# A change to a kernel

A Trainium2 kernel in raw Bass. Each change is traced through the code before it is run; then its result is given, and at the end why.

## The inputs

From the reference program:

~~~python
kernel_name = 'mk_hybrid_d2_jaxref_r8_68a1e7'
~~~

The reference program's inputs, by name, type and shape:

~~~text
L0_attn_a_x: float32 [2, 512, 256]
L0_attn_a_Wq: float32 [256, 2048]
L0_attn_a_Wk: float32 [256, 2048]
L0_attn_a_Wv: float32 [256, 2048]
L0_attn_a_Wo: float32 [2048, 256]
L0_attn_a_betas: float32 [1, 16, 1, 128]
L0_attn_b_Wq: float32 [256, 2048]
L0_attn_b_bq: float32 [2048]
L0_attn_b_Wk: float32 [256, 2048]
L0_attn_b_bk: float32 [2048]
L0_attn_b_Wv: float32 [256, 2048]
L0_attn_b_bv: float32 [2048]
L0_attn_b_Wo: float32 [2048, 256]
L0_attn_b_bo: float32 [256]
L0_ffn_gate_w: float32 [8, 256]
L0_ffn_shared_gate_w: float32 [1, 256]
L0_ffn_shared_gate_up_w: float32 [1408, 256]
L0_ffn_shared_down_w: float32 [256, 704]
L0_ffn_w13: float32 [8, 352, 256]
L0_ffn_w2: float32 [8, 256, 176]
L1_attn_a_Wq: float32 [256, 256]
L1_attn_a_bq: float32 [256]
L1_attn_a_Wk: float32 [64, 256]
L1_attn_a_bk: float32 [64]
L1_attn_a_Wv: float32 [64, 256]
L1_attn_a_bv: float32 [64]
L1_attn_a_Wo: float32 [256, 256]
L1_attn_a_bo: float32 [256]
L1_attn_b_Wq: float32 [256, 256]
L1_attn_b_Wk: float32 [256, 64]
L1_attn_b_Wv: float32 [256, 64]
L1_attn_b_Wout: float32 [256, 256]
L1_ffn_gate_w: float32 [8, 256]
L1_ffn_w1: float32 [8, 256, 352]
L1_ffn_w2: float32 [8, 176, 256]
L1_ffn_sw1: float32 [176, 256]
L1_ffn_sw2: float32 [176, 256]
L1_ffn_sw3: float32 [256, 176]
~~~

## The kernel

This version passes the check below. Parts that the changes do not touch are left out, as marked.

~~~python
from contextlib import ExitStack
import concourse.bass as bass
from concourse import mybir
ALU = mybir.AluOpType
ACT = mybir.ActivationFunctionType
AX = mybir.AxisListType
F32 = mybir.dt.float32
F32R = mybir.dt.float32r
BF16 = mybir.dt.bfloat16
U32 = mybir.dt.uint32
I32 = mybir.dt.int32
P = 128
B, S, D = 2, 512, 256
# ... lines 14 to 21 left out
N_EXP, TOP_K, INTER = 8, 2, 176
# ... lines 23 to 25 left out
TILES = (TOK * TOP_K + N_EXP * (P - 1)) // P
# ... lines 27 to 48 left out
        self.engine, self.sem, self.n = engine, sem, 0
# ... lines 50 to 58 left out
def keep_busy(pe, res, bank, n):
    for _ in range(n):
        pe.matmul(bank, res.zeros[:, 0:P], res.zeros[:], start=True, stop=True, skip_group_check=True)
# ... lines 62 to 77 left out
        self.res = res
# ... lines 79 to 105 left out
class Norm:
    def __init__(self, nc, ctx, sem, name, res, banks, xn=None, by_segment=False, measured="",
                 by_run=False):
        sb = lambda what, shape: ctx.enter_context(nc.sbuf_tensor(f"{name}_{what}", shape, F32))
        self.res, self.banks, self.by_segment, self.measured, self.by_run = res, banks, by_segment, measured, by_run
# ... lines 111 to 123 left out
    def normalise(self, dve):
        x, res = self.res.x, self.res
        for h in range(NHALF):
            if self.measured != "both":
                dve.wait_ge(self.of.rstd_done, h + 1)
            elif h == 1:
                dve.wait_ge(self.of.rstd_done, 1)
            for t in range(h * TB, (h + 1) * TB):
                dve.tensor_scalar(self.xn[:, t, :], x[:, t, :], res.moments[:, t, 0:1], res.rstd[:, t:t + 1],
                                  ALU.subtract, ALU.mult).then_inc(self.normed, 1)
# ... lines 134 to 179 left out
def ffn_stage(nc, name, res, shared, experts, gate_w, routing, scratch, owner_is_gated, renormalise, measured, out, held_hi=None):
# ... lines 181 to 184 left out
    with ExitStack() as ctx:
        sem = ctx.enter_context(Semaphores(nc, name))
        sb = lambda what, shape, dt=F32: ctx.enter_context(nc.sbuf_tensor(f"{name}_{what}", shape, dt))
# ... lines 188 to 190 left out
        banks = [ctx.enter_context(nc.psum_tensor(f"{name}_bank{i}", [P, HALF], F32)) for i in range(8)]
# ... lines 192 to 228 left out
        before = sb("before", [P, 2, N_EXP, N_EXP])
# ... lines 230 to 257 left out
        acc_ready, acc_read, y_added = sem("acc_ready"), sem("acc_read"), sem("y_added")
# ... lines 259 to 274 left out
        def final(engine, n):
            engine.wait_ge(acc_read, (4 if early else 0) + n + 1)
# ... lines 277 to 338 left out
        def _(pe):
            def fill(bank, column, n, half):
                at = slice(half * HALF, (half + 1) * HALF)
                for c in range(DC):
                    w = slice(column + c * P, column + (c + 1) * P)
                    last = product(pe, bank[:], (w_hi[:, n % 3, w], w_lo[:, n % 3, w]),
                                   (res.xh[:, c, at], res.xl[:, c, at]), c == 0, c == DC - 1)
                return last
            def up(n, half):
# ... lines 348 to 352 left out
                fill(gate_bank[half], SH_GATE, n, half).then_inc(gate_ready, 1)
# ... lines 354 to 357 left out
                fill(up_bank[half], SH_UP, n, half).then_inc(up_ready, 1)
            def up_last(half):
                pe.wait_ge(raw_lo_done, n_shared)
                fill(last_bank[half], SH_GATE, n_shared - 1, half).then_inc(gate_ready, 1)
# ... lines 362 to 456 left out
            def turn_h(i):
                pe.wait_ge(h_e_done, i + 1)
                if i < 2 and early:
                    pe.wait_ge(acc_read, i + 1)
# ... lines 461 to 466 left out
            def expert_down(i):
                pe.wait_ge(he_lo_done, i + 1)
                if i < 2 and early:
                    pe.wait_ge(acc_read, i + 3)
# ... lines 471 to 477 left out
            def find_owners(i):
                some = min(4, TILES - i)
# ... lines 480 to 534 left out
        def _(act):
# ... lines 536 to 554 left out
            act.activation(probs[:], shifted[:], ACT.Exp).then_inc(exp_done, 1)
            if owner_is_gated:
                act.activation(gate_exp[:], logits[:, :, N_EXP], ACT.Exp, scale=-1.0).then_inc(exp_done, 1)
            def shared_run(some):
                for n in some:
# ... lines 560 to 636 left out
        def _(dve):
# ... lines 638 to 659 left out
            norm.normalise(dve)
# ... lines 661 to 732 left out
            def shared_run(some):
                for n in some:
# ... lines 735 to 740 left out
            def add_shared(b, run):
# ... lines 742 to 757 left out
                last.then_inc(acc_read, 1)
            def add_tiles(n):
                dve.wait_ge(y_back[n], 16 * TOP_K)
                if early:
                    dve.wait_ge(acc_read, n + 1)
# ... lines 763 to 793 left out
            def diagonal(half):
                some = slice(half * TB, (half + 1) * TB)
                dve.tensor_tensor(weight_diagonal[:, some, :], res.ident[:].unsqueeze(1).broadcast_to([P, TB, P]), spread(token_w[:, some, 1], P),
# ... lines 797 to 870 left out
HEADS, DH = 16, 128
# ... lines 872 to 877 left out
def wide_stage(nc, name, res, t, by_run):
    scale = 1.0 / DH ** 0.5
    with ExitStack() as ctx:
        sem = ctx.enter_context(Semaphores(nc, name))
        sb = lambda what, shape, dt=F32: ctx.enter_context(nc.sbuf_tensor(f"{name}_{what}", shape, dt))
        banks = [ctx.enter_context(nc.psum_tensor(f"{name}_bank{i}", [P, HALF], F32)) for i in range(8)]
        acc, s_bank, t_bank, o_bank, fill_bank = banks[:2], banks[2:4], banks[4:6], banks[6], banks[7]
        ring = (*s_bank, *t_bank)
# ... lines 886 to 909 left out
        k_ready, v_ready, q_ready = sem("k_ready"), sem("v_ready"), sem("q_ready")
        k_done, v_done, q_done = sem("k_done"), sem("v_done"), sem("q_done")
        scores_ready, max_done, exp_done, inverse_done, probs_done = (
            sem("scores_ready"), sem("max_done"), sem("exp_done"), sem("inverse_done"), sem("probs_done"))
# ... lines 914 to 927 stand in the diff
            return t_bank[(3 * h + u) % 2]
        def units(engine, unit):
            with engine.Fori(0, GROUPS - 1) as i:
                for b in range(B):
# ... lines 932 to 982 left out
        def _(pool):
            norm.gpsimd(pool)
            def split(i, some):
                for p in some:
# ... lines 987 to 989 left out
                    pool.tensor_tensor(w_hi[:, p, :], w_raw[:, p, :], res.zero[:].broadcast_to([P, DC * WIDE]),
# ... lines 991 to 994 left out
            def move_q(i):
                pool.wait_ge(scores_ready, 3 * B * GROUP * i)
                pool.wait_ge(q_done, Q_FILLS * (i + 1))
                pool.tensor_tensor(q[:, 1, :], q_next[:], res.zero[:].broadcast_to([P, GROUP * S]),
# ... lines 999 to 1005 left out
            pool.tensor_tensor(res.x[:], res.x[:], bo[:].unsqueeze(1).broadcast_to([P, NT, D]), ALU.add).then_inc(bo_added, 1)
# ... lines 1007 to 1020 left out
        def _(pe):
            keep_busy(pe, res, acc[0][:], 7)
            norm.tensor(pe)
            keep_busy(pe, res, acc[0][:], 7)
# ... lines 1025 to 1028 left out
            def fill(i, b, kind, f, bank):
# ... lines 1030 to 1053 left out
            def next_fills(fills):
                for i, b, kind, f in fills:
                    U = B * i + b
                    if f:
                        read, n = {"k": (k_done, 4 * U + f), "q": (q_done, Q_FILLS * i + f), "v": (v_done, 4 * U + f)}[kind]
                    elif kind == "v":
                        read, n = k_done, 4 * U + 4
                    elif kind == "k" and b == 0:
                        read, n = q_done, Q_FILLS * (i + 1)
# ... lines 1063 to 1065 left out
                    fill(i, b, kind, f, fill_bank)
            def scores(b, h, n, u):
                if u == 2:
                    pe.wait_ge(exp_done, 4 * n + 2)
                for r in UNIT_ROWS[u]:
                    to = score_bank(h, r)
                    pe.matmul(to, q[:, b, h * S + r * P:h * S + (r + 1) * P], k[:, b, h, 0:(r + 1) * P],
                              start=r == UNIT_ROWS[u][0], stop=False, skip_group_check=True)
                    last = pe.matmul(to[:, r * P:(r + 1) * P], res.ident_bf[:], res.causal[:],
                                     start=False, stop=True, skip_group_check=True)
                last.then_inc(scores_ready, 1)
# ... lines 1077 to 1085 left out
            def attend(b, h, n):
                pe.wait_ge(probs_t_done, 3 * n + 3)
                for j in range(TB):
                    last = pe.matmul(o_bank[:, j * P:S], v[:, b, j, h * DH:(h + 1) * DH], probs_t[:, j, j * P:S],
                                     start=j == 0, stop=j == TB - 1, skip_group_check=True)
                last.then_inc(o_ready, 1)
            def project_out(h, n):
                pe.wait_ge(o_lo_done, n + 1)
                for j in range(TB):
                    at = slice(j * P, (j + 1) * P)
                    last = product(pe, acc[j // 2][:, j % 2 * D:(j % 2 + 1) * D], (o_hi[:, at], o_lo[:, at]),
                                   (w_hi[:, 2, h * D:(h + 1) * D], w_lo[:, 2, h * D:(h + 1) * D]), h == 0 and j % 2 == 0,
                                   h == GROUP - 1)
                last.then_inc(out_done, 1)
            def unit(i, b, more):
                U = B * i + b
                for h in range(GROUP):
# ... lines 1103 to 1106 left out
                    if h and not more:
                        keep_busy(pe, res, fill_bank[:], 4)
# ... lines 1109 to 1112 left out
                    if follows:
                        pe.wait_ge(exp_done, 4 * n + 3)
                        scores(*head_after, 0)
                    else:
                        keep_busy(pe, res, fill_bank[:], 8)
                    turn(h, n, 2)
                    if follows:
                        pe.wait_ge(exp_done, 4 * n + 4)
                        scores(*head_after, 1)
# ... lines 1122 to 1124 left out
                    if h and not more:
                        project_out(h - 1, n - 1)
                    attend(b, h, n)
                    next_fills(fills[1])
                    if follows:
                        scores(*head_after, 2)
                    next_fills(fills[2])
                    if h == 0:
                        pe.wait_ge(acc_read, signals(2 * U))
                        pe.wait_ge(w_split[2], i + 1)
                    if not follows:
                        keep_busy(pe, res, fill_bank[:], 4)
                    if more or h + 1 == GROUP:
                        project_out(h, n)
                    next_fills(fills[3])
            evacuated = {"k": k_done, "q": q_done, "v": v_done}
            for g, (kind, f) in enumerate(FIRST_FILLS):
                if g == 2:
                    pe.wait_ge(norm.lo_done, norm.ready(1))
                if kind == "q" and f in (0, Q_FILLS // 2):
                    pe.wait_ge(wq_split, 1 if f == 0 else 2)
# ... lines 1146 to 1156 stand in the diff
        @block.scalar
        def _(act):
            def high_q(a):
                act.wait_ge(wq_loaded[a], 16)
# ... lines 1161 to 1171 left out
            def exponentials(h, n, u):
                for r in UNIT_ROWS[u]:
                    act.wait_ge(max_done, 4 * n + max(r, 1) + 1)
                    act.activation(probs[:, h % 2, r, 0:(r + 1) * P], score_bank(h, r), ACT.Exp,
# ... lines 1176 to 1183 left out
            def unit(i, b, more):
                U = B * i + b
                for h in range(GROUP):
# ... lines 1187 to 1189 left out
                    def next_fills(fills):
                        for i1, b1, kind, f in fills:
                            if kind == "k":
                                if f == 0:
                                    act.wait_ge(bk_loaded, 16 * i1 + 16)
                                k_evacuated(B * i1 + b1, b1, f, fill_bank)
# ... lines 1196 to 1204 left out
                    act.activation(o_hi[:], o_bank[:], ACT.Copy).then_inc(o_hi_done, 1)
                    next_fills(fills[1])
                    if follows:
                        exponentials(*after, 2)
                    next_fills(fills[2] + fills[3])
            act.wait_ge(bk_loaded, 16)
            for f in range(GROUP):
# ... lines 1212 to 1217 stand in the diff
            units(act, unit)
        @block.vector
        def _(dve):
            for one in (acc_read,):
                dve.sem_inc(one, 1)
            norm.statistics(dve)
            norm.normalise(dve)
# ... lines 1225 to 1237 left out
            def evacuated(i, b, kind, f, bank):
                if kind == "q":
                    dve.wait_ge(q_ready, Q_FILLS * i + f + 1)
                    subs = slice(2 * f, 2 * f + 2)
                    for b1, to in ((0, q[:, 0, :]), (1, q_next[:])):
                        last = dve.scalar_tensor_tensor(
                            to.rearrange("p (t s) -> p s t", s=HEADS)[:, subs, :],
                            bank[:].rearrange("p (s b t) -> p s b t", s=2, b=B)[:, :, b1, :], scale,
                            spread(bq[:, subs], P), ALU.mult, ALU.add)
                    last.then_inc(q_done, 1)
                if kind == "v":
                    if f == 0:
                        dve.wait_ge(bv_loaded, 16 * i + 16)
                    dve.wait_ge(v_ready, TB * (B * i + b) + f + 1)
                    dve.tensor_tensor(v[:, b, f, :], bank[:], bv[:], ALU.add).then_inc(v_done, 1)
            def row_max(h, n, u):
                dve.wait_ge(scores_ready, 3 * n + u + 1)
                for r in UNIT_ROWS[u]:
                    dve.tensor_reduce(neg_max[:, 4 * h + r:4 * h + r + 1], score_bank(h, r), AX.X, ALU.max,
                                      negate=True).then_inc(max_done, 1)
            def normalise(h, n, u):
                for r in UNIT_ROWS[u]:
                    one = row_sum[:, 4 * h + r:4 * h + r + 1]
                    dve.wait_ge(exp_done, 4 * n + r + 1)
                    dve.reciprocal(one, one).then_inc(inverse_done, 1)
                    dve.wait_ge(inverse_done, 4 * n + r + 1)
                    mine = probs[:, h % 2, r, 0:(r + 1) * P]
                    dve.tensor_scalar(mine, mine, one, None, ALU.mult).then_inc(probs_done, 1)
            def measure(half, rows_final):
                dve.wait_ge(acc_read, rows_final)
# ... lines 1268 to 1270 left out
            def add_to_stream(U, b):
                dve.wait_ge(out_done, GROUP * (U + 1))
                for a in range(2):
                    two = res.x[:, b * TB + 2 * a:b * TB + 2 * a + 2, :]
                    dve.tensor_tensor(two, acc[a][:].rearrange("p (t d) -> p t d", d=D), two, ALU.add).then_inc(acc_read, 1)
            def unit(i, b, more):
                U = B * i + b
                for h in range(GROUP):
# ... lines 1279 to 1281 left out
                    def next_fills(fills):
                        for one in fills:
                            evacuated(*one, fill_bank)
                    if follows:
                        row_max(*after, 0)
                        row_max(*after, 1)
                        normalise(*after, 0)
                        normalise(*after, 1)
                    next_fills(fills[0])
                    dve.wait_ge(o_hi_done, n + 1)
                    dve.tensor_tensor(o_lo[:], o_bank[:], f32(o_hi[:]), ALU.subtract).then_inc(o_lo_done, 1)
                    next_fills(fills[1])
                    if follows:
                        row_max(*after, 2)
                        normalise(*after, 2)
                    next_fills(fills[2] + fills[3])
                    if not more and h == 1:
                        measure(0, signals(2 * U))
# ... lines 1300 to 1309 stand in the diff
Q_HEADS, KV_HEADS, HD = 16, 4, 16
PER_KV = Q_HEADS // KV_HEADS
SLOT = P // KV_HEADS
GQ_COLS = DC * P + D
GK_COLS = 2 * DC * P
WHOLE = 2 * P
def causal_gqa_stage(nc, name, res, t, held_hi):
    RING = 4
    with ExitStack() as ctx:
        sem = ctx.enter_context(Semaphores(nc, name))
        sb = lambda what, shape, dt=F32: ctx.enter_context(nc.sbuf_tensor(f"{name}_{what}", shape, dt))
# ... lines 1321 to 1339 left out
        o_raw, inverse, o = sb("o_raw", [P, S]), sb("inverse", [P, S]), sb("o", [P, S])
# ... lines 1341 to 1359 left out
        UNITS = B * PER_KV
# ... lines 1361 to 1368 left out
        def ring_order():
            both = lambda kind, U, n, some=(0, 1): [(kind, U, n, h) for h in some]
# ... lines 1371 to 1375 left out
            for U in range(UNITS):
                ahead = U + 1 < UNITS
                for x in range(PAIR_STEPS):
                    j, p = divmod(x, 2)
                    if ahead:
                        order.append(("natural", U + 1, TB - 1 - j, p))
                    order.append(("scores", U, j, 1 - p))
                    if x == 1:
                        order += [("q", U + 2)] * (U + 2 < UNITS)
                    if x == 5 and not ahead:
                        order += [("out", n) for n in outs_in(U)]
                order.append(("att", U))
                if ahead:
# ... lines 1389 to 1395 left out
        def single(*step):
            return held(*step)[:, 0, :]
# ... lines 1398 to 1401 left out
        def read(step):
# ... lines 1403 to 1411 left out
            if kind == "scores":
                return exp_done, scores_count(*at)
            if kind in ("q", "shift", "att"):
                return {"q": q_rotated, "shift": q_shift_done, "att": o_copied}[kind], at[0] + 1
# ... lines 1416 to 1442 left out
        def _(pe):
            keep_busy(pe, res, single("q", 0), 7)
            norm.tensor(pe)
            keep_busy(pe, res, single("q", 0), 3)
# ... lines 1447 to 1466 left out
            def project_q(U):
# ... lines 1468 to 1470 left out
                for n in range(DC):
                    last = product(pe, single("q", U), pair(w_hi, w_lo, c, slice(n * P, (n + 1) * P)),
# ... lines 1473 to 1490 left out
            def shift_queries(U):
                take("shift", U)
                to = single("shift", U)
                if U == 0:
                    keep_busy(pe, res, to, 9)
# ... lines 1496 to 1513 left out
            def step(U, x):
# ... lines 1515 to 1518 left out
                for_exp = take("scores", U, j, 1 - p)
# ... lines 1520 to 1538 left out
            def scores(U, j):
                to = {h: take("scores", U, j, h) for h in (1, 0)}
                queries_shifted(U, j)
                for part in range(2):
                    for g in range(KV_HEADS):
                        scores_of(U, j, g, part, to[g // 2])
                for g in (2, 3, 0, 1):
                    last = mask_scores(g, to[g // 2])
                    if g % 2:
                        last.then_inc(scores_ready, 1)
            def attend(U, j):
                b = U // PER_KV
                pe.wait_ge(exp_done, scores_count(U, j, 0))
                if j == 0:
                    take("att", U)
                    pe.wait_ge(v_done, b + 1)
                for g in range(KV_HEADS):
                    last = pe.matmul(single("att", U)[slot(g), j * P:S], v[:, b * TB + j, slot(g)], exps[j][:, g, :],
                                     start=j == 0, stop=j == TB - 1, skip_group_check=True)
                last.then_inc(attended, 1)
            def project_out(n):
                to = take("out", n)
                pe.wait_ge(o_lo_done, OUTS[n][-1] + 1)
                pe.wait_ge(wo_split, 1)
                for U in OUTS[n]:
                    for j in range(TB):
                        last = product(pe, to[:, j // 2, j % 2 * D:(j % 2 + 1) * D],
                                       pair(o_hi, o_lo, U % 3, slice(j * P, (j + 1) * P)),
                                       (w_hi[:, U % PER_KV, wo], w_lo[:, U % PER_KV, wo]),
                                       U == OUTS[n][0] and j % 2 == 0, U == OUTS[n][-1])
                last.then_inc(out_ready, 1)
# ... lines 1570 to 1580 left out
            for U in range(UNITS):
                ahead = U + 1 < UNITS
                for j in range(TB):
                    if ahead:
                        step(U, 2 * j)
                        step(U, 2 * j + 1)
                    else:
                        scores(U, j)
                    if j == 0 and U + 2 < UNITS:
                        project_q(U + 2)
                    if j == 2 and not ahead:
                        for n in outs_in(U):
                            project_out(n)
                attend(U, 0)
                attend(U, 1)
                if ahead:
# ... lines 1597 to 1599 left out
                if ahead:
                    for n in outs_in(U):
                        project_out(n)
            keep_busy(pe, res, held("att", UNITS - 1)[:, 1, :], 20)
            project_out(len(OUTS) - 1)
            keep_busy(pe, res, held("att", UNITS - 1)[:, 1, :], 9)
        @block.scalar
        def _(act):
# ... lines 1608 to 1619 left out
            def shifted(U):
# ... lines 1621 to 1623 left out
                act.activation(q_shift[:, U % 2, :], single("shift", U), ACT.Copy).then_inc(q_shift_done, 1)
            def exponentials(U, j, h):
# ... lines 1626 to 1628 left out
                act.activation(exps[j][:, 2 * h:2 * h + 2, :], held("scores", U, j, h)[:, :, 0:S - j * P], ACT.Exp).then_inc(exp_done, 1)
            def copy_o(U):
# ... lines 1631 to 1633 left out
                act.activation(o_raw[:], single("att", U), ACT.Copy).then_inc(o_copied, 1)
# ... lines 1635 to 1639 left out
            act.activation(warm[:], res.zero[:], ACT.Exp)
# ... lines 1641 to 1655 left out
            for U in range(UNITS):
                if U:
                    copy_o(U - 1)
                for j in range(TB):
                    exponentials(U, j, 1)
# ... lines 1661 to 1667 stand in the diff
            high_o(UNITS - 1)
        @block.vector
        def _(dve):
            def norm_low(n):
# ... lines 1672 to 1692 left out
            def rotate_q(U):
# ... lines 1694 to 1697 left out
                dve.scalar_tensor_tensor(q[:], single("q", U), bq[:, c:c + 1], turn_q[:], ALU.add, ALU.mult).then_inc(q_rotated, 1)
# ... lines 1699 to 1704 left out
            def row_max(U, r, h):
                dve.wait_ge(nat_ready, natural_count(U, r, h))
                if U:
                    dve.wait_ge(shift_lo, U)
                dve.tensor_reduce(neg_max[:, r, 2 * h:2 * h + 2], held("natural", U, r, h)[:, :, 0:(r + 1) * P],
                                  AX.X, ALU.max, negate=True).then_inc(max_done, 1)
# ... lines 1711 to 1721 left out
            def scale_o(U):
                if U + 1 < UNITS:
                    dve.wait_ge(o_copied, U + 1)
                    attended_values = o_raw[:]
                else:
                    dve.wait_ge(attended, TB * UNITS)
                    attended_values = single("att", U)
# ... lines 1729 to 1734 stand in the diff
                dve.reciprocal(by_query_inverse[:], by_query[:].rearrange("p (b r) -> p b r", r=SLOT)[:, :, HD]).then_inc(sums_inverted, 1)
                dve.wait_ge(sums_inverted, U + 1)
                if U:
                    dve.wait_ge(o_scaled, U)
                dve.transpose(inverse[:], by_query_inverse[:].unsqueeze(2).broadcast_to([P, S // SLOT, SLOT])).then_inc(inverse_done, 1)
                dve.wait_ge(inverse_done, U + 1)
                if U:
                    dve.wait_ge(o_lo_done, U)
                dve.tensor_tensor(o[:], inverse[:], attended_values, ALU.mult).then_inc(o_scaled, 1)
            def low_o(U):
                dve.wait_ge(o_hi_done, U + 1)
                dve.tensor_tensor(o_lo[:, U % 3, :], o[:], f32(o_hi[:, U % 3, :]), ALU.subtract).then_inc(o_lo_done, 1)
            def add_to_stream(n):
                b = OUTS[n][0] // PER_KV
                mine = res.x[:, b * TB:(b + 1) * TB, :]
                dve.wait_ge(out_ready, n + 1)
                if n:
                    dve.wait_ge(out_added, n)
                dve.tensor_tensor(mine, held("out", n)[:].rearrange("p a (t d) -> p (a t) d", d=D), mine,
                                  ALU.add).then_inc(out_added, 1)
# ... lines 1755 to 1760 left out
            norm.normalise(dve)
# ... lines 1762 to 1774 left out
            for r in (3, 2, 1, 0):
                row_max(0, r, 0)
                row_max(0, r, 1)
# ... lines 1778 to 1784 left out
            low_k(1)
            shift_k(1)
            for U in range(UNITS):
                ahead = U + 1 < UNITS
# ... lines 1789 to 1816 stand in the diff
RMS_EPS = 1e-6
FILLS = PER_KV + 1
def rms_gqa_stage(nc, name, res, t):
    with ExitStack() as ctx:
        sem = ctx.enter_context(Semaphores(nc, name))
        sb = lambda what, shape, dt=F32: ctx.enter_context(nc.sbuf_tensor(f"{name}_{what}", shape, dt))
        banks = [ctx.enter_context(nc.psum_tensor(f"{name}_bank{i}", [P, HALF], F32)) for i in range(8)]
        acc, s_bank, o_banks, sum_bank = banks[:2], banks[2:6], banks[6:8], banks[7]
        norm = Norm(nc, ctx, sem, f"{name}_ln", res, [b[:] for b in s_bank], measured="first")
# ... lines 1826 to 1849 left out
        exp_of_zero = sb("exp_of_zero", [P, 1])
# ... lines 1851 to 1861 left out
        k_stacked, q_stacked, exp_first = sem("k_stacked"), sem("q_stacked"), sem("exp_first")
# ... lines 1863 to 1865 left out
        o_hi_done, o_lo_done, out_done, acc_read = sem("o_hi_done"), sem("o_lo_done"), sem("out_done"), sem("acc_read")
# ... lines 1867 to 1869 left out
        UNITS = B * PER_KV
# ... lines 1871 to 1881 left out
        def _(sp):
# ... lines 1883 to 1906 left out
            for G in range(1, UNITS):
# ... lines 1908 to 1930 left out
        def _(pe):
            keep_busy(pe, res, sum_bank[:], 7)
            norm.tensor(pe)
            keep_busy(pe, res, sum_bank[:], 3)
# ... lines 1935 to 1940 left out
            def fill(m):
                b, f = fills[m]
                release(ring(m))
                if m < 2:
                    pe.wait_ge(norm.lo_done, norm.ready(0))
                    pe.wait_ge(*((kv_split, 1) if m == 0 else (wq_split, 1)))
                if 2 <= m < 4:
                    pe.wait_ge(norm.lo_done, m + 1)
                if m == FILLS:
                    pe.wait_ge(norm.lo_done, norm.ready(1))
                for c in range(DC):
                    at = slice(c * P, (c + 1) * P)
                    w = pair(w_hi, w_lo, f, at) if f < PER_KV else pair(kv_hi, kv_lo, slice((2 * c + 1) * P, (2 * c + 2) * P))
                    last = product(pe, s_bank[ring(m) % 4][:], w, pair(res.xh, res.xl, c, batch(b)), c == 0, c == DC - 1)
                last.then_inc(fill_ready, 1)
# ... lines 1956 to 1984 left out
            for m in range(FILLS):
                fill(m)
# ... lines 1987 to 1990 left out
            fill(FILLS)
            fill(FILLS + 1)
            sum_squares(FILLS)
            release(SPREAD_AT)
            spread_rms(0, s_bank[SPREAD_AT % 4])
            for m in range(FILLS + 2, len(fills)):
                fill(m)
# ... lines 1998 to 2000 left out
            def scores(s, h):
                G, j = divmod(s, TB)
                b = G // PER_KV
                if s:
                    pe.wait_ge(exp_done, 4 * (s - 1) + 2 * h + 2)
                keys = slice(b * S + j * P, b * S + (j + 1) * P)
                if G == 0:
                    if j == 0:
                        pe.wait_ge(q_split, 1)
                        pe.wait_ge(k_lo_done, 1)
                    for part in (k_hi, k_lo):
                        for g in (2 * h, 2 * h + 1):
                            last = pe.matmul(s_bank[g][:], part[slot(g), keys], q_both[slot(g), 0, :],
                                             start=part is k_hi, stop=part is k_lo, skip_group_check=True)
                            if part is k_lo:
                                last.then_inc(scores_ready, 1)
                    return
                if j == 0:
                    pe.wait_ge(q_stacked, STACK * G)
                    pe.wait_ge(k_stacked, STACK * (b + 1))
                for i in range(2):
                    pe.matmul(s_bank[2 * h + i][:], k_rows[two_slots(i), h, keys], q_rows[two_slots(i), G % Q_RING, h, :],
                              start=True, stop=True, skip_group_check=True).then_inc(scores_ready, 1)
# ... lines 2024 to 2037 left out
                last.then_inc(o_ready, 1)
            def project_out(G, j):
                b, c = divmod(G, PER_KV)
                if j == 0:
# ... lines 2042 to 2049 stand in the diff
                        wo, c == 0 and j % 2 == 0, True).then_inc(out_done, 1)
            pe.wait_ge(fill_copied, len(fills))
            pe.wait_ge(rms_applied, 1)
            for G in range(UNITS):
# ... lines 2054 to 2076 stand in the diff
        @block.scalar
        def _(act):
            def norm_high(k):
                h, c = divmod(k, DC)
# ... lines 2081 to 2093 left out
            for m, (b, f) in enumerate(fills):
# ... lines 2095 to 2097 left out
                act.activation(qk[:, f, batch(b)], s_bank[ring(m) % 4][:], ACT.Copy).then_inc(fill_copied, 1)
# ... lines 2099 to 2104 left out
            act.activation(exp_of_zero[:], res.zero[:], ACT.Exp).then_inc(exp_first, 1)
            for s in range(TB * UNITS):
# ... lines 2107 to 2112 left out
                for g in range(KV_HEADS):
                    act.wait_ge(scores_ready, 4 * s + g + 1)
                    act.activation(exps[:, s % 2, g, :], s_bank[g][:], ACT.Exp,
                                   scale=rms[:, b, 1, j:j + 1]).then_inc(exp_done, 1)
        @block.vector
        def _(dve):
# ... lines 2119 to 2124 left out
            norm.normalise(dve)
# ... lines 2126 to 2180 left out
            def invert(G):
                o_bank = o_banks[G % 2]
# ... lines 2183 to 2185 left out
                dve.transpose(by_query, o_bank[:]).then_inc(sums_turned, 1)
# ... lines 2187 to 2194 left out
            def divide(G):
# ... lines 2196 to 2200 left out
                dve.tensor_tensor(o, inverse, o_banks[G % 2][:], ALU.mult).then_inc(o_done, 1)
                dve.wait_ge(o_done, G + 1)
                if G >= 2:
                    dve.wait_ge(out_done, TB * (G - 1))
# ... lines 2205 to 2212 stand in the diff
            def measure(half, rows_final):
                dve.wait_ge(acc_read, rows_final)
                for t in range(half * TB, (half + 1) * TB):
                    following.stats(dve, t)
# ... lines 2217 to 2221 left out
            apply_rms(0, s_bank[SPREAD_AT % 4])
# ... lines 2223 to 2228 left out
            rotate(0, 1)
            split_q(1)
            for G in range(UNITS):
                if G:
# ... lines 2233 to 2244 stand in the diff
            divide(UNITS - 1)
            add_to_stream(1)
            measure(1, 4)
SEG = 64
# ... lines 2249 to 2255 left out
def recurrent_stage(nc, name, res, t):
    scale = 1.0 / DH ** 0.5
    with ExitStack() as ctx:
        sem = ctx.enter_context(Semaphores(nc, name))
        sb = lambda what, shape, dt=F32: ctx.enter_context(nc.sbuf_tensor(f"{name}_{what}", shape, dt))
# ... lines 2261 to 2281 left out
        att = v[:].rearrange("p s n -> p (s n)").rearrange("p (c t) -> p c t", c=HEADS)
# ... lines 2283 to 2323 left out
        def att_of(h, half):
            return att.rearrange("p c (a k h) -> p a k h c", a=2, h=GROUP)[:, half, :, h, :]
# ... lines 2326 to 2368 left out
        def _(pool):
# ... lines 2370 to 2375 left out
            def split(slot, n, done):
                pool.wait_ge(w_loaded[slot], 16 * n)
                pool.tensor_tensor(w_hi[:, slot, :], w_raw[:, slot, :], res.zero[:].broadcast_to([P, DC * WIDE]),
# ... lines 2379 to 2401 left out
        def _(pe):
# ... lines 2403 to 2407 left out
            keep_busy(pe, res, memory_bank[0][:, 0, :], 10)
            pe.wait_ge(norm.lo_done, norm.ready(1))
            pe.wait_ge(mask_step, 3)
            def fill(m, slot, bank, ready):
                h, half = divmod(m, 2)
                for c in range(DC):
                    w = slice(c * WIDE + h * DH, c * WIDE + (h + 1) * DH)
                    last = product(pe, bank[:], (w_hi[:, slot, w], w_lo[:, slot, w]),
                                   (res.xh[:, c, half_at(half)], res.xl[:, c, half_at(half)]), c == 0, c == DC - 1)
                last.then_inc(ready, 1)
            def k_fill(G, m):
# ... lines 2419 to 2422 left out
                fill(m, K_SLOT, work[m % 2], k_ready)
# ... lines 2424 to 2435 left out
            def job(G, x, first):
# ... lines 2437 to 2445 left out
                if kind == "q":
                    if m == 0:
                        pe.wait_ge(w_split[Q_SLOT], G + 1)
                    fill(m, Q_SLOT, work[x % 4], q_ready)
# ... lines 2450 to 2477 left out
            def scores(G, h):
                if h:
                    pe.wait_ge(exp_done, SEGS * (GROUP * G + h))
                for j in range(PAIRS):
                    for b in range(B):
                        to = slice(j * P + b * SEG, j * P + (b + 1) * SEG)
                        for side in range(2):
                            n = SEGS * h + 2 * j + side
                            pe.matmul(work[0][rows(side), to], segments(q[:])[:, n, b, :], segments(k[:])[:, n, b, :],
                                      start=j == 0 and b == 0, stop=False, skip_group_check=True)
                pe.matmul(work[0][:], res.ident_bf[:], seg_mask[:].unsqueeze(1).broadcast_to([P, SEGS, SEG]),
                          start=False, stop=True, skip_group_check=True).then_inc(scores_ready, 1)
# ... lines 2490 to 2512 left out
            def project_out(G, i):
                pe.wait_ge(w_split[O_SLOT + i], G + 1)
                pe.wait_ge(o_lo_done, o_parts * G + i + 1)
                for n in range(GROUP):
                    c, w = i * GROUP + n, slice(n * D, (n + 1) * D)
                    for a in range(2):
                        at = slice(a * P, (a + 1) * P)
                        last = product(pe, memory_bank[a][:, 0, 0:D], (o_hi[:, c, at], o_lo[:, c, at]),
                                       (w_hi[:, O_SLOT + i, w], w_lo[:, O_SLOT + i, w]), c == 0, c == HEADS - 1)
                last.then_inc(out_done, 1)
            def scan(G, more):
                if G == 0:
                    keep_busy(pe, res, memory_bank[0][:, 0, :], 3)
                pe.wait_ge(kq_read, 2 * CHAINS * (G + 1))
                pe.wait_ge(v_done, SEGS * (G + 1))
                scores(G, 0)
# ... lines 2529 to 2531 left out
                for seg in range(SEGS):
# ... lines 2533 to 2540 left out
                    if G == 0 and seg == 0:
                        keep_busy(pe, res, memory_bank[0][:, 0, :], 4)
# ... lines 2543 to 2545 left out
                    if odd and h + 1 < GROUP:
                        scores(G, h + 1)
# ... lines 2548 to 2553 left out
            def group(G, more):
                scan(G, more)
                pe.wait_ge(read_done, 2 * (SEGS - 1) * (G + 1))
                if not more:
                    keep_busy(pe, res, work[0][:], 5)
# ... lines 2559 to 2568 left out
                if not more:
                    keep_busy(pe, res, work[0][:], 11)
                for i in range(o_parts):
                    project_out(G, i)
# ... lines 2573 to 2582 left out
            keep_busy(pe, res, work[0][:], 6)
        @block.scalar
        def _(act):
# ... lines 2586 to 2593 left out
            act.activation(gate[:], gate[:], ACT.Exp, scale=-1.0).then_inc(gate_step, 1)
# ... lines 2595 to 2600 left out
            def exponentials(G, h, some):
                if 0 in some:
# ... lines 2603 to 2638 left out
            def high_part(G, i):
                act.activation(part_of(o_hi, i), part_of(att, i), ACT.Copy).then_inc(o_hi_done, 1)
# ... lines 2641 to 2689 left out
        def _(dve):
# ... lines 2691 to 2720 left out
            def deltas(G, seg, u):
                last_one = seg == SEGS - 1
                dve.wait_ge(retrieved_ready, step(G, seg, u))
                some = slice(1, 2) if last_one else slice(0, 2)
                dve.reciprocal(inverse[:, u, some, :], retrieved[u][:, some, :, DH]).then_inc(inverse_done, 1)
# ... lines 2726 to 2747 left out
            def normalise(G, h):
                dve.wait_ge(exp_done, SEGS * (GROUP * G + h + 1))
                dve.reciprocal(row_sum[:, h % 2, :], row_sum[:, h % 2, :]).then_inc(sum_inverse, 1)
                dve.wait_ge(sum_inverse, GROUP * G + h + 1)
                dve.tensor_tensor(probs[:, h % 2, :, :], probs[:, h % 2, :, :], spread(row_sum[:, h % 2, :], SEG),
                                  ALU.mult).then_inc(probs_done, 1)
# ... lines 2754 to 2827 left out
class ExpertSplit:
    def __init__(self, nc, ctx, sem, name, res, experts, parts, columns):
        sb = lambda what, dt: ctx.enter_context(nc.sbuf_tensor(f"{name}_{what}", [P, columns], dt))
        self.res, self.experts, self.parts, self.columns = res, experts, parts, columns
# ... lines 2832 to 2834 left out
    def piece(self, pool, n, expert, at, first=False):
# ... lines 2836 to 2842 left out
        for h in range(2):
            some = slice(h * half, (h + 1) * half)
            pool.tensor_tensor(self.hi[:, some], f32(self.lo[:, some]), self.res.zero[:].broadcast_to([P, half]), ALU.add).then_inc(self.hi_done, 1)
        for h in range(2):
            some = slice(h * half, (h + 1) * half)
            pool.wait_ge(self.hi_done, 2 * n + h + 1)
            pool.tensor_tensor(self.lo[:, some], f32(self.lo[:, some]), f32(self.hi[:, some]), ALU.subtract).then_inc(self.lo_done, 1)
# ... lines 2850 to 2856 left out
        sb = lambda what, shape, dt=F32: ctx.enter_context(nc.sbuf_tensor(what, shape, dt))
# ... lines 2858 to 2863 left out
        self.zero = sb("zero", [P, 1])
# ... lines 2865 to 2867 left out
def load_stage(nc, res, x, consts):
    with ExitStack() as ctx:
        sem = ctx.enter_context(Semaphores(nc, "start"))
# ... lines 2871 to 2886 left out
        def _(pool):
            pool.wait_ge(made, 1)
            pool.memset(res.causal[:], 0.0).then_inc(made, 1)
            pool.memset(res.zero[:], 0.0).then_inc(made, 1)
# ... lines 2891 to 2895 left out
def build_program(nc, t, out, stages=STAGES):
    with ExitStack() as ctx:
        res = Residual(nc, ctx)
        t = {**t, "x_mid": nc.dram_tensor("x_mid", (SEG, SEGS // 2, 2, B, D), F32, kind="Internal").ap()}
        for n in range(2):
            t[f"experts{n}_parts"] = [nc.dram_tensor(f"experts{n}_{part}", (N_EXP, P, EXP_COLS), F32, kind="Internal").ap()
# ... lines 2902 to 2953 left out
def routing_layout(np):
    experts, some = np.arange(N_EXP), np.arange(P)
# ... lines 2956 to 3045 left out
~~~

## The check

Each version is built for the chip and then run in the instruction-level simulator with its race detector on. The run must end, and the outputs must be finite and agree with the reference within bounds. A version can fail by a data race, a semaphore race, a deadlock, NaN or inf, wrong values, a read of memory that it has not written, or a refusal by the build. The simulator fills memory that was never written with NaN and refuses most reads of bytes that still belong to an earlier tile.

## Change 1, to the kernel above

~~~diff
--- before.py
+++ after.py
@@ -914,14 +914,16 @@
         turned, probs_t_done = sem("turned"), sem("probs_t_done")
         o_ready, o_hi_done, o_lo_done, out_done = sem("o_ready"), sem("o_hi_done"), sem("o_lo_done"), sem("out_done")
         k_hi_done, q_moved = sem("k_hi_done"), sem("q_moved")
-        bo_added, acc_read = sem("bo_added"), sem("acc_read")
+        bo_added, acc_read, exp_first = sem("bo_added"), sem("acc_read"), sem("exp_first")
+        exp_of_zero = sb("exp_of_zero", [P, 1])
         x_stored, x_back = sem("x_stored"), sem("x_back")
         group_w = (t["wb_k"], t["wb_v"], t["wb_o"])
         Q_FILLS = 8
         K_FILLS, V_FILLS = [("k", f) for f in range(4)], [("v", f) for f in range(4)]
         Q_ALL = [("q", f) for f in range(Q_FILLS)]
         FILLS_OF = (Q_ALL + K_FILLS + V_FILLS, K_FILLS + V_FILLS)
-        FIRST_FILLS = K_FILLS + Q_ALL + V_FILLS
+        FIRST_FILLS = K_FILLS + Q_ALL
+        first_values = (fill_bank, o_bank, *t_bank)
         def score_bank(h, r):
             return s_bank[(3 * h + UNIT_OF_ROW[r]) % 2][:, ROW_AT[r]:ROW_AT[r] + (r + 1) * P]
         def turned_bank(h, u):
@@ -1146,11 +1148,15 @@
                 if g >= 4:
                     pe.wait_ge(evacuated[FIRST_FILLS[g - 4][0]], FIRST_FILLS[g - 4][1] + 1)
                 fill(0, 0, kind, f, ring[g % 4])
+            for f in (0, 1):
+                fill(0, 0, "v", f, first_values[f])
+            pe.wait_ge(q_done, Q_FILLS)
+            for u in (0, 1):
+                scores(0, 0, 0, u)
+            for f in (2, 3):
+                fill(0, 0, "v", f, first_values[f])
+            scores(0, 0, 0, 2)
             pe.wait_ge(v_done, TB)
-            for u in range(3):
-                if u == 2:
-                    keep_busy(pe, res, o_bank[:], 7)
-                scores(0, 0, 0, u)
             keep_busy(pe, res, o_bank[:], 5)
             units(pe, unit)
             keep_busy(pe, res, fill_bank[:], 9)
@@ -1212,6 +1218,7 @@
                 k_evacuated(0, 0, f, ring[f])
                 if f == 1:
                     high_q(1)
+            act.activation(exp_of_zero[:], res.zero[:], ACT.Exp).then_inc(exp_first, 1)
             act.wait_ge(wq_split, 2)
             for u in range(3):
                 exponentials(0, 0, u)
@@ -1300,10 +1307,16 @@
                 add_to_stream(U, b)
             for g, (kind, f) in enumerate(FIRST_FILLS):
                 evacuated(0, 0, kind, f, ring[g % 4])
-            for u in range(3):
+            for f in (0, 1):
+                evacuated(0, 0, "v", f, first_values[f])
+            for u in (0, 1):
                 row_max(0, 0, u)
-            for u in range(3):
+            for f in (2, 3):
+                evacuated(0, 0, "v", f, first_values[f])
+            for u in (0, 1):
                 normalise(0, 0, u)
+            row_max(0, 0, 2)
+            normalise(0, 0, 2)
             dve.wait_ge(bo_added, 1)
             units(dve, unit)
             measure(1, signals(2 * B * GROUPS))
@@ -1661,7 +1674,7 @@
                     exponentials(U, j, 0)
                     if j == 0 and U + 2 < UNITS:
                         high_q(U + 2)
-                    if j == 1 and U:
+                    if j == (3 if U + 1 < UNITS else 1) and U:
                         high_o(U - 1)
                 if U + 1 < UNITS:
                     shifted(U + 1)
@@ -1729,6 +1742,8 @@
                 if U:
                     dve.wait_ge(sums_inverted, U)
                 dve.transpose(by_query[:], attended_values).then_inc(sums_turned, 1)
+            def scale_rest(U):
+                attended_values = o_raw[:] if U + 1 < UNITS else single("att", U)
                 dve.wait_ge(sums_turned, U + 1)
                 if U:
                     dve.wait_ge(inverse_done, U)
@@ -1789,28 +1804,33 @@
                 if ahead:
                     row_max(U + 1, 3, 0)
                     row_max(U + 1, 3, 1)
-                if U:
-                    scale_o(U - 1)
                 if U + 2 < UNITS:
                     rotate_q(U + 2)
                 if ahead:
                     row_max(U + 1, 2, 0)
+                if U:
+                    scale_o(U - 1)
+                if ahead:
                     row_max(U + 1, 2, 1)
                 if U + 2 < UNITS:
                     split_q(U + 2)
-                if U:
-                    low_o(U - 1)
                 if ahead:
                     row_max(U + 1, 1, 0)
+                if U:
+                    scale_rest(U - 1)
+                if ahead:
                     row_max(U + 1, 1, 1)
                     row_max(U + 1, 0, 0)
                     row_max(U + 1, 0, 1)
                     split_shift(U + 1)
+                if U:
+                    low_o(U - 1)
                 for n in outs_in(U):
                     add_to_stream(n)
                 if U == PER_KV + 2:
                     measure(0, len([units for units in OUTS if units[-1] < PER_KV]))
             scale_o(UNITS - 1)
+            scale_rest(UNITS - 1)
             low_o(UNITS - 1)
             add_to_stream(len(OUTS) - 1)
             measure(1, len(OUTS))
@@ -2042,8 +2062,8 @@
                     pe.wait_ge(o_lo_done, G + 1)
                     if G == 0:
                         pe.wait_ge(wo_split, 1)
-                    if c == 0 and b:
-                        pe.wait_ge(acc_read, 2)
+                if c == 0 and b and j % 2 == 0:
+                    pe.wait_ge(acc_read, j // 2 + 1)
                 at = slice(j * P, (j + 1) * P)
                 wo = (w_hi[:, c, DC * P:GQ_COLS], w_lo[:, c, DC * P:GQ_COLS])
                 product(pe, acc[j // 2][:, j % 2 * D:(j % 2 + 1) * D], (o_hi[:, G % 2, at], o_lo[:, G % 2, at]),
@@ -2054,23 +2074,22 @@
                 for j in range(TB):
                     s = TB * G + j
                     scores(s, 0)
-                    if G >= 2 and j < 2:
-                        project_out(G - 2, j + 2)
-                    if G and j >= 2:
-                        project_out(G - 1, j - 2)
+                    if G >= 2 and j < 3:
+                        project_out(G - 2, j + 1)
+                    if G and j == 3:
+                        project_out(G - 1, 0)
                     scores(s, 1)
                     if s:
                         attend(s - 1)
                     if G == 0 and j == 1:
                         pe.wait_ge(sums_read, 2)
                         spread_rms(1, sum_bank)
-            for j in (2, 3):
-                project_out(UNITS - 2, j)
             pe.wait_ge(exp_done, 4 * (TB * UNITS - 1) + 2)
             keep_busy(pe, res, s_bank[0][:], 4)
             attend(TB * UNITS - 1)
-            keep_busy(pe, res, s_bank[0][:], 4)
-            keep_busy(pe, res, s_bank[0][:], 16)
+            for j in (1, 2, 3):
+                project_out(UNITS - 2, j)
+            keep_busy(pe, res, s_bank[0][:], 11)
             for j in range(TB):
                 project_out(UNITS - 1, j)
             keep_busy(pe, res, s_bank[0][:], 9)
@@ -2205,8 +2224,8 @@
                 dve.tensor_copy(o_hi[:, G % 2, :], o).then_inc(o_hi_done, 1)
                 dve.wait_ge(o_hi_done, G + 1)
                 dve.tensor_tensor(o_lo[:, G % 2, :], o, f32(o_hi[:, G % 2, :]), ALU.subtract).then_inc(o_lo_done, 1)
-            def add_to_stream(b):
-                for a in range(2):
+            def add_to_stream(b, some=(0, 1)):
+                for a in some:
                     dve.wait_ge(out_done, TB * (PER_KV * (b + 1) - 1) + 2 * a + 2)
                     two = res.x[:, b * TB + 2 * a:b * TB + 2 * a + 2, :]
                     dve.tensor_tensor(two, acc[a][:].rearrange("p (t d) -> p t d", d=D), two, ALU.add).then_inc(acc_read, 1)
@@ -2233,12 +2252,14 @@
                     invert(G - 1)
                     divide(G - 1)
                 if G == PER_KV + 1:
-                    add_to_stream(0)
+                    add_to_stream(0, (0,))
                 if G + 2 < UNITS:
                     rotate(*divmod(G + 2, PER_KV))
                     if G == 0:
                         apply_rms(1, sum_bank)
                     split_q(G + 2)
+                if G == PER_KV + 1:
+                    add_to_stream(0, (1,))
                 if G == PER_KV + 2:
                     measure(0, 2)
             invert(UNITS - 1)
~~~

### Trace

1. Hunks in order.
 - Wide names: adds sem `exp_first` and `exp_of_zero` [128,1] fp32; `FIRST_FILLS` drops from 16 to 12 entries; `first_values` is banks 7, 6, 4, 5.
 - Wide PE: value fills 0 and 1, a `q_done` wait, scores 0 and 1, value fills 2 and 3, scores 2, then the `v_done` wait; a `keep_busy` on `o_bank` goes.
 - Wide ACT: one Exp into `exp_of_zero`.
 - Wide DVE: evacuations, `row_max` and `normalise` interleaved.
 - Causal ACT: `high_o(U - 1)` moves to j=3 except in the last unit.
 - Causal DVE: `scale_o` split into `scale_o` and `scale_rest`, with `low_o` later.
 - Rms PE: `acc_read` wait per bank; three of each unit's four projections move one step later.
 - Rms DVE: `add_to_stream(0)` split by bank.

2. Wide PE banks. `ring` is banks 2, 3, 4, 5. Entries g=0..3 are k and g=4..11 are q 0..7, so q4..q7 sit last in banks 2..5. At g=4..7 PE waits `k_done` 1..4; at g=8..11 it waits `q_done` 1..4. Then v0 goes to bank 7 and v1 to bank 6. Could either bank still be in use? The printed earlier writes on PE are `keep_busy` on `acc[0]` (bank 0) and the norm. The norm's bank list is left out, but g=2 waits `norm.lo_done` at `norm.ready(1)`, the second-half mark, before these fills. No printed reader of banks 6 or 7 precedes them.

3. `pe.wait_ge(q_done, Q_FILLS)` is 8, so banks 2..5 have all been evacuated. Scores u=0 use `s_bank[0]` (bank 2) and u=1 `s_bank[1]` (bank 3). v2 and v3 then use banks 4 and 5, which held q6 and q7. All four are covered by that wait.

4. Do the scores have q and k? `q[:, 0, :]` is written by the first of two DVE instructions, with `q_done` on the second. The Trainium skill, under PSUM, calls the VectorE queue strict FIFO, and the increment fires on completion, so the earlier write is covered. For k, PE passed `k_done` 4 at g=7. The body of `k_evacuated` is left out, but `k_done` is also what a later unit's first value fill waits on as `4 * U + 4`. The operands are present.

5. Scores u=2 return to bank 2 after `exp_done` 2. From `max(r, 1)` and the bank sizes, rows 0 and 1 are unit 0, row 2 is unit 1, row 3 is unit 2. Exponentials of rows 0 and 1 follow `max_done` 2, so both readers of bank 2 are finished.

6. Is there a cycle in the start sequence? DVE: q 0..7, then v0, v1 (`v_ready` 1, 2, which PE issues without needing more of DVE), `row_max` 0 and 1 (`scores_ready` 1, 2), v2, v3 (`v_ready` 3, 4), `normalise` 0 and 1 (`exp_done` 1..3), `row_max` 2 (`scores_ready` 3), `normalise` 2 (`exp_done` 4). ACT needs `max_done` 2, 2, 3, 4, and the first three are given before DVE first waits on `exp_done`. PE needs `exp_done` 2 for scores 2, which depends only on `max_done` 2. `inverse_done` still counts rows 0..3 in order. The chain drains.

7. Into the units: PE waits `v_done` 4 before `keep_busy` on bank 6, the turns into banks 4 and 5, and the next fills in bank 7. The next head's u=0 takes `s_bank[1]` after `exp_done` 3, which is row 2. Counts meet the existing formulas.

8. `exp_of_zero` is written once by ACT from `res.zero`, which Pool memsets in the load stage. `exp_first` has no printed waiter, so no wait can be met wrongly. Growth is 4 bytes a partition before padding.

9. Causal stage, DVE trip U=3: `row_max(4,3,*)`, `rotate_q(5)`, `row_max(4,2,0)`, `scale_o(2)` (`o_copied` 3, then `sums_turned` 3), `row_max(4,2,1)`, `split_q(5)`, `row_max(4,1,0)`, `scale_rest(2)` (`o_scaled` 3), the remaining maxima, `split_shift(4)`, `low_o(2)` (`o_hi_done` 3). Can ACT block this? ACT trip 3 runs `copy_o(2)`, exponentials j=0..3 with `high_q(5)` after those of j=0, `high_o(2)`, `shifted(4)`. `high_o(2)` needs `o_scaled` 3, given before DVE reaches `split_shift(4)`; `shifted(4)`, which follows `high_o`, presumably needs `split_shift(4)`. That order agrees with DVE's.

10. PE against it: with U ahead, all scores and naturals are issued, then attends, then the left-out lines 1597-1599, then `project_out`, which waits `o_lo_done`. `low_o` now stands behind `split_shift(U + 1)`, so the projection on PE waits behind that too. The `shift_queries` call is in unseen lines; the second `if ahead:` just after them fits a shift followed by unconditional attends. Nothing printed contradicts this.

11. Last unit, U=7: PE projects at j=2. ACT runs `high_o(6)` at j=1, after scores j=0 and j=1 only. DVE skips all maxima and runs `scale_o(6)`, `scale_rest(6)`, `low_o(6)`. The exception in the condition prevents a wait cycle here.

12. Reuse across the split: `by_query` is rewritten after `sums_inverted` U, from the previous trip's `scale_rest`. `o` is rewritten after `o_lo_done` U, from the previous trip's `low_o`. `o_raw` is rewritten by `copy_o(U)` in ACT trip U+1, after ACT's `high_o(U - 1)` in trip U, which depends on `o_scaled`. For U=7, `scale_rest` takes `single("att", 7)`, whose `attended` wait is in the preceding `scale_o(7)` on the same engine. Every shared buffer has its edge.

13. Rms PE coverage. G=1: (0,0) at j=3. G=2: (0,1), (0,2), (0,3), then (1,0). G=7: (5,1..3), (6,0). Tail: (6,1..3), (7,0..3). All 32 come in the old order, so `out_done` counts keep their meaning.

14. Is acc protected between batches? (4,0) runs in trip 5 at j=3 and waits `acc_read` 1; `add_to_stream(0, (0,))` waits `out_done` 4·3+2=14, reached by (3,1) in trip 5 at j=0. (4,2), in trip 6 at j=1, waits `acc_read` 2; the second add waits `out_done` 16, reached by (3,3) in trip 5 at j=2. (4,1) touches bank 0 behind (4,0). When DVE reads bank 1 PE may write bank 0; different banks do not collide.

15. DVE in trip 5 also does `divide(4)`, which waits `out_done` 12, given by (2,3) in trip 4 at j=2. At the end `divide(7)` waits 24, given by (5,3) in trip 7 at j=2, before the last attend. `rotate(7)` and `split_q(7)` sit between the two adds, and PE needs the second only in trip 6; their unseen waits cannot be checked. `attend` for G first writes `o_banks[G % 2]` in trip G at j=1; (G-2,0) in trip G-1 already waited `o_lo_done` G-1, after that bank's division.

16. Tail: `keep_busy` on `s_bank[0]` follows `exp_done` 126, and its last reader is 125. `measure(0, 2)` follows both adds, and `measure(1, 4)` needs four.

17. Weighing: no fault found. The riskiest access is the value fills and early scores in banks just used by q, closed by `pe.wait_ge(q_done, Q_FILLS)`. The residual doubt is the left-out order of the shift and projections in the causal stage. The forecast is a pass.

Verdict before the run: it passes the check (chance of passing: 88 in 100).

### Result

The version passed the check. It also gave the right result on a Trainium2 chip.

## Why change 1 passed

A near version deadlocked:

~~~text
DeadlockException: Deadlock detected!
simulate(): machine quiescent with 6 timeline(s) still parked — deadlock:
  Core 0: PE waits for DVE, DVE waits for ACT, ACT waits for PE.
  The program has branches, so an instruction said to be still to come may never run.
  Core 0: PE is stuck at I-15435 (EventSemaphore, just before kernel.py:56): s4_o_lo_done (Sem153) is 6 and must be >= 7. DVE I-16254 (TensorTensor, kernel.py:1761) would add 1, but DVE is stuck at it; 1 more instruction would add to it.
[cut]
~~~

From that version to this one:

~~~diff
--- before.py
+++ after.py
@@ -1675,5 +1675,5 @@
                     if j == 0 and U + 2 < UNITS:
                         high_q(U + 2)
-                    if j == 3 and U:
+                    if j == (3 if U + 1 < UNITS else 1) and U:
                         high_o(U - 1)
                 if U + 1 < UNITS:
~~~

The easiest place to break was the last causal unit. With `UNITS` = 8, PE in unit 7 issues `scores(7, 0)` to `scores(7, 2)`. At j=2, before `scores(7, 3)`, it calls `project_out`, which waits `pe.wait_ge(o_lo_done, OUTS[n][-1] + 1)`.

In the near version `if j == 3 and U:` put `high_o(6)` behind `exponentials(7, 3, 1)`, which needs `scores(7, 3)`. The cycle is therefore: PE waits for `low_o(6)` on DVE, DVE waits for `o_hi_done` from ACT, and ACT waits for scores that PE has not issued.

The message names this ring. PE is stuck with `s4_o_lo_done` at 6, needing 7. DVE I-16254 would add 1 but is stuck. That instruction is likely `low_o(6)`; the one more that would add is likely `low_o(7)`. ACT's instruction is not shown, so its wait is likely the one for the j=3 scores.

`if j == (3 if U + 1 < UNITS else 1) and U:` puts `high_o(6)` after the j=1 exponentials, whose scores PE issues before it parks. Earlier units may use j=3, because there `project_out` follows all the unit's steps.

The deciding rule comes from code and message: an engine parked on a wait issues nothing later in its stream.

The trace in hindsight. Step 11 decided it: it set PE's projection at j=2 against ACT's `high_o(6)` at j=1 and named the exception as what prevents a cycle, though it did not spell out the three waits.

Step 1 is false: "three of each unit's four projections move one step later". For units 0 to 5 all four move: index 0 from j=2 to j=3, 1 from j=3 to the next trip's j=0, 2 from j=0 to j=1, and 3 from j=1 to j=2.

Steps 2, 4, 9, 10, 12 and 15 leaned on left-out lines: the norm's banks, `k_evacuated`, the waits in `split_shift` and `high_o`, the place of the shift, and those of `rotate` and `split_q`. The pass settles these doubts for the simulator; the chip run gave right results too.

To carry over. When a step is moved later in one engine's loop, trace the last trip separately: if another engine there consumes its result before issuing what the later place waits on, the move closes a cycle.
